# A change to a kernel

A Trainium2 kernel in raw Bass. Each change is traced through the code before it is run; then its result is given, and at the end why.

## The inputs

From the reference program:

~~~python
kernel_name = 'mk_conv_attn_hybrid_d2_conv_nchw128_r4_a0959e'
~~~

The reference program's inputs, by name, type and shape:

~~~text
x: float32 [32, 32, 16, 25]
L0_conv_A_learned: float32 [25, 25]
L0_conv_A_flat: float32 [25, 25]
L0_conv_A_intra: float32 [25, 25]
L0_conv_A_inter: float32 [25, 25]
L0_conv_Wgc: float32 [32, 32]
L0_conv_bn_gc: float32 [4, 32]
L0_conv_Wb1: float32 [8, 32]
L0_conv_bn_b1: float32 [4, 8]
L0_conv_Wt1: float32 [8, 8, 5]
L0_conv_bn_t1: float32 [4, 8]
L0_conv_Wb2: float32 [8, 32]
L0_conv_bn_b2: float32 [4, 8]
L0_conv_Wt2: float32 [8, 8, 5]
L0_conv_bn_t2: float32 [4, 8]
L0_conv_Wb3: float32 [8, 32]
L0_conv_bn_b3: float32 [4, 8]
L0_conv_bn_p3: float32 [4, 8]
L0_conv_Wb4: float32 [8, 32]
L0_conv_bn_b4: float32 [4, 8]
L1_attn_rotation_params: float32 [1024]
L1_attn_entangle_params: float32 [1024]
L1_attn_Wq: float32 [32, 32]
L1_attn_Wk: float32 [32, 32]
L1_attn_Wv: float32 [32, 32]
L1_ffn_W: float32 [32, 32]
L1_ffn_V: float32 [32, 32]
L1_ffn_gamma: float32 [32]
L1_ffn_beta: float32 [32]
~~~

## The kernel

This version passes the check below. Parts that the changes do not touch are left out, as marked.

~~~python
from contextlib import ExitStack
import numpy as np
import concourse.bass as bass
from concourse import mybir
F32 = mybir.dt.float32
BF16 = mybir.dt.bfloat16
I32 = mybir.dt.int32
ALU = mybir.AluOpType
ACT = mybir.ActivationFunctionType
B, C, T, V = 32, 32, 16, 25
N = T * V
NB = 4
G = B // NB
PAIRS = G // 2
P = NB * C
BR, CB, K = 4, C // 4, 5
CH = C // 2
TT, MT = 4, 100
# ... lines 19 to 29 left out
FULL = N // P
# ... lines 31 to 34 left out
RB = 8
EP = 3
# ... lines 37 to 51 left out
def build(nc, x_tok, x, consts, out):
    with ExitStack() as ctx:
        def sb(name, shape, dt=F32):
            return ctx.enter_context(nc.sbuf_tensor(name, shape, dt))
        def sem(name):
            return ctx.enter_context(nc.semaphore(name))
        cst = sb("cst", [P, ALL_W])
# ... lines 59 to 61 left out
        t0 = sb("t0", [P, G, N])
        vst = sb("vst", [P, G, TILES, C])
        vt = sb("vt", [P, G, P])
        kf, qf = (sb(name, [P, G, N]) for name in ("kf", "qf"))
        ek, eq = (sb(name, [P, G, N], BF16) for name in ("ek", "eq"))
        ul = sb("ul", [P, 2, L, G // 2, NC])
        yb = sb("yb", [P, L + 1, G, NC])
        ys, yd = (sb(name, [P, G, NC])[:, :, :] for name in ("ys", "yd"))
        outs = kf
# ... lines 71 to 78 stand in the diff
        stat = sb("stat", [P, G, 6])
        wc = sb("wc", [P, P])
        flag = sb("flag", [1, 1], I32)
        ps = ctx.enter_context(nc.psum_tensor("ps", [P, 8, 512], F32))
        sq = [sb(f"sq{h}", [P, N])[:, :] for h in range(2)]
# ... lines 84 to 103 left out
        rden = piece(N)
        es = piece(N)
        ep = piece(3 * N // 2, BF16).rearrange("p (s n) -> p s n", n=N)
# ... lines 107 to 115 left out
        bn_s2, bn_h2 = col(19, 3), col(22, 3)
        mv, tot, nvar, lnv, rsv, scl, shf, okc = (
# ... lines 118 to 132 stand in the diff
                             "k1_ready", "q1_ready", "k_squared", "q_copied", "v_done", "v_ready", "vt_ready", "e_done", "es_ready", "e_step",
                             "e_ready"))
        (s_done, st_done, e1_done, et_done, p_ready, pv_done, us_ready, spread_done, w2_done, rden_ready, nrm_ready, t1_ready) = (
            sem(n) for n in ("s_done", "st_done", "e1_done", "et_done", "p_ready", "pv_done", "us_ready", "spread_done", "w2_done",
                             "rden_ready", "nrm_ready", "t1_ready"))
        wc_done, wc_ready, centered2, cen_ready, sq2_ready, var2_done, ln2_ready, rs2_ready, wx_done, u2_ready, stat_ready = (
            sem(n) for n in ("wc_done", "wc_ready", "centered2", "cen_ready", "sq2_ready", "var2_done", "ln2_ready", "rs2_ready",
                             "wx_done", "u2_ready", "stat_ready"))
        log_ready = sem("log_ready")
        bn_c, bn_pe, bn_act, primed, cmp_c, cmp_pe, flag_ok, added = (
            sem(n) for n in ("bn_c", "bn_pe", "bn_act", "primed", "cmp_c", "cmp_pe", "flag_ok", "added"))
        start_ok = [sem("start_ok0"), sem("start_ok1")]
# ... lines 145 to 151 stand in the diff
        PRIMED = 3 * SLOT
        PRIME_ORDER = (0, 4, 1, 5, 2, 6)
        FILL_BANK, SMALL_BANK = 3, 7
        LAST_STEP_ADDS = L + 1
# ... lines 156 to 162 stand in the diff
            return ps[:, 4 * h + p // 3, SLOT * (p % 3):SLOT * (p % 3 + 1)]
        def seed_count(sweep, s):
            return s // 3 + 1 + (PLACES // 3 + 1) * sweep - 1 if sweep else (s - SKIP - 1) // 3 + 1
        def y_half(h, s):
# ... lines 167 to 173 stand in the diff
        def at(t, g):
            return t[:, bass.ds(g, 1), :].rearrange("p o n -> p (o n)")
        block = ctx.enter_context(nc.Block())
        @block.sync
        def _(sp):
# ... lines 179 to 203 stand in the diff
                for b in range(NB):
                    sp.dma_start(sums[C * b:C * b + C, :],
# ... lines 206 to 211 stand in the diff
                    for g in range(4 * h, 4 * h + 4, OUT_G):
                        sp.dma_start(out[g:g + OUT_G].rearrange("g p n -> p g n"),
                                     outs[:, g:g + OUT_G, :]).then_inc(out_done, 16)
                sp.wait_ge(out_done, 16 * (G // OUT_G) * sums)
            store_output(1)
            sp.wait_ge(flag_ok, 1)
            with sp.If(sp.value_load(flag[0:1, 0:1], min_val=0, max_val=1) != 0):
                store_output(2)
        @block.gpsimd
        def _(pool):
            fills = [(zp[h][:, o:o + PAD], 0.0) for h in range(2) for o in (0, PAD + N)]
            fills += [(t[:, :, :].rearrange("p g n -> p (g n)").bitcast(F32), TWO_ONES) for t in (ek, eq)]
            fills += [(vst[:, :, :, C - 1:C].rearrange("p g t o -> p (g t o)"), 1.0)]
            for n, (t, v) in enumerate(fills):
# ... lines 226 to 229 left out
            pool.wait_ge(early_in, 16)
            def square_parts(i):
# ... lines 232 to 238 stand in the diff
                pool.wait_ge(e_step, 3 * i + 2)
                nc.gpsimd.tensor_tensor(b, es, c_("third").to_broadcast([P, N]), ALU.mult).then_inc(e_step, 1)
                pool.wait_ge(e_step, 3 * i + 3)
                nc.gpsimd.tensor_tensor(f, es, b, ALU.add).then_inc(e_ready, 1)
            def tail_values(g):
                pool.wait_ge(v_ready, g + 1)
                nc.gpsimd.tensor_tensor(
# ... lines 246 to 264 stand in the diff
        @block.scalar
        def _(act):
            nc.scalar.preload_act_table_set("natural_log_exp_and_others")
            act.wait_ge(early_in, 16)
# ... lines 269 to 278 left out
            def y_relu(i):
                for par in range(2):
                    act.wait_ge(mixed, 2 * i + par + 1)
                    nc.scalar.activation(y4[par], ps[:, 2 * par + 1, 0:N], ACT.Relu, bias=bn_h2[:, S_GC:S_GC + 1],
                                         scale=bn_s2[:, S_GC:S_GC + 1]).then_inc(y_ready, 1)
# ... lines 284 to 286 left out
            def branches(i):
                for par in range(2):
# ... lines 289 to 294 stand in the diff
                    g = 2 * i + par
                    act.wait_ge(ts_ready, g + 1)
                    nc.scalar.activation(at(t0, g), ts[par], ACT.Relu,
                                         bias=bn_h2[:, S_POST:S_POST + 1]).then_inc(t0_ready, 1)
# ... lines 299 to 310 left out
            def kq_copies(i):
                for par in range(2):
                    g = 2 * i + par
                    act.wait_ge(kq_done, g + 1)
                    for dst, s, n, ready in ((kf, sqk, 4, k1_ready), (qf, sqq, 5, q1_ready)):
                        nc.scalar.copy(dst[:, g, :], ps[:, n + 2 * par, 0:N])
                        nc.scalar.activation(s[par], ps[:, n + 2 * par, 0:N], ACT.Square).then_inc(ready, 1)
            def v_copy(g, bank):
                act.wait_ge(v_done, g + 1)
                nc.scalar.copy(vst[:, g, :, 0:C - 1],
                               ps[:, bank, 0:TILES * C].rearrange("p (t c) -> p t c", c=C)[:, :, 0:C - 1]).then_inc(
# ... lines 322 to 325 left out
            def e_copy(i, par):
                act.wait_ge(e_done, 2 * i + par + 1)
                if i:
                    act.wait_ge(e_ready, i)
                lo, hi = 2 * C * par, 2 * C * (par + 1)
                nc.scalar.copy(es[lo:hi], ps[lo:hi, 5 + 2 * par, 0:N]).then_inc(es_ready, 1)
# ... lines 332 to 344 left out
            for i in range(PAIRS - 1):
# ... lines 346 to 353 left out
            def inner(g, q):
                act.wait_ge(s_done, FULL * g + q + 1)
                nc.scalar.activation(prob[g % 2][:, NB * q:NB * q + NB, :], ps[:, 0:NB, 0:N], ACT.Exp,
                                     scale=2.0).then_inc(e1_done, 1)
# ... lines 358 to 364 left out
                nc.scalar.activation(p, p, ACT.Exp).then_inc(p_ready, 1)
            def outer_tail(g):
# ... lines 367 to 375 stand in the diff
                    if g > 0:
                        act.wait_ge(u2_ready, g)
                    nc.scalar.activation(rs2, ps[:, bank, 0:N], ACT.Ln, bias=c_("eps")).then_inc(ln2_ready, 1)
# ... lines 379 to 389 stand in the diff
                    act.wait_ge(pv_done, g - 1)
                inner(g, 0)
# ... lines 392 to 401 stand in the diff
            squares(PAIRS - 1)
            inner(0, 0)
            inverse_roots(PAIRS - 1)
            inner(0, 1)
            outer(0, 0)
            kq_squares(PAIRS - 1)
            inner(0, 2)
            outer(0, 1)
            e_copies(PAIRS - 1)
            for g in range(1, G):
                weights(g)
# ... lines 413 to 426 stand in the diff
            nc.scalar.activation(rsv, lnv, ACT.Exp, scale=-0.5).then_inc(bn_act, 1)
            nc.scalar.preload_act_table_set("sigmoid_and_others")
            def step(h, sweep, s):
                nc.scalar.activation(y_half(h, s + 1), step_slot(h, place(sweep, s)), ACT.Sigmoid).then_inc(y_ok[h], 1)
            def steps(base):
                for s in range(L):
                    for h in range(2):
                        act.wait_ge(pre[h], base + s)
                        step(h, 1, s)
# ... lines 436 to 439 left out
            for s in range(SKIP + 1, L):
                for h in range(2):
                    act.wait_ge(pre[h], s - SKIP)
                    step(h, 0, s)
# ... lines 444 to 450 left out
        def _(dve):
# ... lines 452 to 456 left out
            dve.wait_ge(early_in, 16)
# ... lines 458 to 469 left out
            link(nc.vector.tensor_tensor(bn_s2, bn_s, c_("pass"), ALU.add))
# ... lines 471 to 477 left out
            def y_copy(i):
                for par in range(2):
                    dve.wait_ge(v_mixed, 2 * i + par + 1)
                    nc.vector.tensor_copy(y0[par], ps[:, 2 * par, 0:N]).then_inc(y0_ready, 1)
            def tap_inputs(i):
                for par in range(2):
                    g = 2 * i + par
                    z = zp[par]
                    dve.wait_ge(zp_ready, g + 1)
                    nc.vector.tensor_tensor(mx[par][64:96, :], z[64:96, PAD - V:PAD - V + N],
# ... lines 488 to 494 stand in the diff
                    mid = z[64:96, PAD:PAD + N]
                    nc.vector.tensor_tensor(mid, mid, mx[par][64:96, :], ALU.max).then_inc(pooled, 1)
            def add_x(i):
                for par in range(2):
                    dve.wait_ge(tapped, 2 * i + par + 1)
                    nc.vector.scalar_tensor_tensor(out=ts[par], in0=ps[:, 2 * par + 1, 0:N],
                                                   scalar=bn_s2[:, S_POST:S_POST + 1], in1=at(t0, 2 * i + par),
                                                   op0=ALU.mult, op1=ALU.add).then_inc(ts_ready, 1)
# ... lines 503 to 512 left out
            tap_inputs(0)
            dve.wait_ge(wc_done, 1)
            nc.vector.tensor_copy(wc[:, :], ps[:, 5, 0:P]).then_inc(wc_ready, 1)
            dve.wait_ge(x_in, 16)
            add_x(0)
            nc.vector.tensor_copy(
                last_row[:, :].rearrange("p (b c) -> p b c", b=NB),
# ... lines 520 to 522 left out
            nc.vector.tensor_tensor(rest[:, :], c_("ident"), last_row[:, :], ALU.subtract).then_inc(rows_ready, 1)
            for i in range(PAIRS - 1):
                y_copy(i + 1)
                norm(i)
                tap_inputs(i + 1)
                add_x(i + 1)
            norm(PAIRS - 1)
# ... lines 530 to 537 left out
                                      ps[:, 4 + 2 * par, 0:TILES * C].rearrange("p (t c) -> p t c", c=C)[
                                          :, :, 0:C - 1]).then_inc(v_ready, 1)
            dve.wait_ge(w2_made, 1)
# ... lines 541 to 560 stand in the diff
                    dve.wait_ge(var2_done, g)
# ... lines 562 to 568 stand in the diff
                    dve.wait_ge(t1_ready, g)
                nc.vector.tensor_tensor(nrm, ps[:, bank, 0:N], rden, ALU.mult).then_inc(nrm_ready, 1)
# ... lines 571 to 577 stand in the diff
                                        ps[:, bank, 0:N].rearrange("p (c s) -> p s c", s=L),
                                        rs2.rearrange("p (c s) -> p s c", s=L), ALU.mult).then_inc(u2_ready, 1)
            def stats(g):
                dve.wait_ge(u2_ready, g + 1)
                nc.vector.bn_stats(stat[:, g, :], ul[:, g // 4, :, g % 4, :]).then_inc(stat_ready, 1)
            for g in range(1, G):
                if g > 1:
# ... lines 585 to 606 stand in the diff
                link(ins, bn_c, bc)
            dve.wait_ge(stat_ready, G)
            blink(nc.vector.bn_aggr(mv, stat[:, :, :].rearrange("p g s -> p (g s)")))
# ... lines 610 to 674 left out
            with dve.If(dve.value_load(flag[0:1, 0:1], min_val=0, max_val=1) != 0):
# ... lines 676 to 683 left out
                dve.wait_ge(out_done, 16 * (G // OUT_G))
                add_residual(2 * L - SKIP + L * (NC - 2))
        @block.tensor
        def _(pe):
            mm_ = nc.tensor.matmul
            def warm():
                mm_(ps[0:PAD, 4, 0:PAD], zp[0][:, 0:PAD], zp[0][:, 0:PAD], start=True, stop=True)
# ... lines 691 to 694 left out
            mm_(ps[0:MT, 2, 0:MT], t2, dd, start=True, stop=True).then_inc(pe_c, 1)
# ... lines 696 to 698 left out
            mm_(ps[0:MT, 2, 0:MT], c_("intraT", MT), ia, start=True, stop=True).then_inc(pe_c, 1)
            mm_(ps[0:MT, 3, 0:MT], c_("interT", MT), ia, start=True, stop=True).then_inc(pe_c, 1)
# ... lines 701 to 703 left out
            mm_(ps[0:MT, 0, 0:MT], c_("flatT", MT), t2, start=True, stop=True).then_inc(pe_c, 1)
# ... lines 705 to 707 left out
            def mix_v(i):
                pe.wait_ge(x_tok_in, 16 * i + 16)
                for par in range(2):
# ... lines 711 to 714 left out
                    for tt in range(TT):
                        for h in range(2):
                            o = P * tt + NB * CH * h
                            last = mm_(ps[NB * CH * h:NB * CH * (h + 1), 2 * par, MT * tt:MT * tt + MT],
                                       xk[par][0:MT, o:o + NB * CH], mlo[:, h, :], start=True, stop=True,
                                       skip_group_check=True)
                    last.then_inc(v_mixed, 1)
            def mix_c(i):
                for par in range(2):
                    pe.wait_ge(y0_ready, 2 * i + par + 1)
                    if i > 0:
                        pe.wait_ge(ts_ready, 2 * i + par - 1)
                    mm_(ps[:, 2 * par + 1, 0:N], c_("mix"), y0[par], start=True, stop=True).then_inc(mixed, 1)
            def branches(i):
                for par in range(2):
                    pe.wait_ge(y_ready, 2 * i + par + 1)
                    mm_(ps[:, 2 * par, 0:N], c_("branch"), y4[par], start=True, stop=True).then_inc(branched, 1)
            def taps(i, pars=(0, 1)):
                for par in pars:
                    o = COLUMNS["taps"][0]
# ... lines 735 to 741 stand in the diff
                    pe.wait_ge(plain_ready, 2 * i + par + 1)
                    mm_(ps[:, 2 * par + 1, 0:N], c_("middle"), zp[par][:, PAD:PAD + N],
                        start=False, stop=True).then_inc(tapped, 1)
            def center(i):
                for par in range(2):
                    g = 2 * i + par
                    pe.wait_ge(t0_ready, g + 1)
                    if i > 0:
                        pe.wait_ge(k1_ready, g - 1)
                    mm_(ps[:, 4 + 2 * par, 0:N], c_("center"), at(t0, g), start=True, stop=True).then_inc(centered, 1)
            def variance(i):
                for par in range(2):
# ... lines 754 to 757 left out
                    mm_(ps[:, 5 + 2 * par, 0:N], c_("mean"), sq[par], start=True, stop=True).then_inc(var_done, 1)
            def project_kq(i):
                for par in range(2):
                    pe.wait_ge(xl_ready, 2 * i + par + 1)
                    mm_(ps[:, 4 + 2 * par, 0:N], aq[:, 1, :], xl[par], start=True, stop=True)
                    mm_(ps[:, 5 + 2 * par, 0:N], aq[:, 0, :], xl[par], start=True, stop=True).then_inc(kq_done, 1)
            def value_products(g, bank):
                for k in range(FULL):
                    mm_(ps[:, bank, P * k:P * k + P], xl[g % 2][:, P * k:P * k + P], c_("ident"),
                        start=True, stop=True, skip_group_check=True)
                for b in range(NB):
                    last = mm_(ps[C * b:C * b + C, bank, P * FULL:P * FULL + C], xl[g % 2][:, N - C:N],
                               c_("ident")[:, C * b:C * b + C], start=True, stop=True, skip_group_check=True)
                last.then_inc(v_done, 1)
# ... lines 772 to 774 left out
            def entropies(i):
                pe.wait_ge(q1_ready, 2 * i + 2)
                for par in range(2):
                    for n, s in enumerate((sqk, sqq)):
                        o = 2 * C * par + C * n
                        last = mm_(ps[o:o + C, 5 + 2 * par, 0:N], c_("sel"), s[par], start=True, stop=True,
                                   skip_group_check=True)
                    last.then_inc(e_done, 1)
            def project_v(i):
                for par in range(2):
# ... lines 785 to 788 left out
                    for n, s in enumerate((sqk, sqq)):
                        o = 2 * C * par + C * n
                        last = mm_(ps[o:o + C, 5 + 2 * par, 0:N], c_("sel"), s[par], start=True, stop=True,
                                   skip_group_check=True)
                    last.then_inc(e_done, 1)
            mix_v(0)
            pe.wait_ge(late_in, 16)
            mix_c(0)
            mm_(ps[:, 6, 0:P], c_("rotT"), c_("wqT"), start=True, stop=True).then_inc(pe_c, 1)
            mm_(ps[:, 7, 0:P], c_("entT"), c_("wkT"), start=True, stop=True).then_inc(pe_c, 1)
            mm_(ps[:, 5, 0:P], c_("center"), c_("wT"), start=True, stop=True).then_inc(wc_done, 1)
# ... lines 800 to 802 left out
            for i in range(PAIRS - 1):
# ... lines 804 to 812 left out
                entropies(i)
            def scores(g, q):
# ... lines 815 to 821 stand in the diff
                    mm_(ps[:, b, 0:N], kf[C * b:C * b + C, g, P * q:P * q + P], qf[C * b:C * b + C, g, :],
                        start=True, stop=False)
                for b in range(NB):
                    r = slice(C * b, C * b + 2 * EP)
                    last = mm_(ps[:, b, 0:N], ek[r, g, P * q:P * q + P], eq[r, g, :], start=False, stop=True)
                last.then_inc(s_done, 1)
            def tail_scores(g):
                if g > 0:
                    pe.wait_ge(et_done, g)
                for b in range(NB):
                    o = slice(C * b, C * b + C)
                    mm_(ps[o, TAIL_BANK, 0:N], kf[o, g, N - C:N], qf[o, g, :], start=True, stop=False,
                        skip_group_check=True)
                for b in range(NB):
                    r = slice(C * b, C * b + 2 * EP)
                    last = mm_(ps[C * b:C * b + C, TAIL_BANK, 0:N], ek[r, g, N - C:N], eq[r, g, :], start=False,
                               stop=True, skip_group_check=True)
                last.then_inc(st_done, 1)
            def products(g, k):
                if k == 0 and g > 0:
                    pe.wait_ge(us_ready, g)
                pe.wait_ge(p_ready, UNITS * g + k + 1)
                for b in range(NB):
                    mm_(ps[C * b:C * b + C, PV_BANK, 0:N], vst[:, g, NB * k + b, :], prob[g % 2][:, NB * k + b, :],
                        start=(k == 0), stop=False, skip_group_check=True)
            def tail_products(g):
                pe.wait_ge(vt_ready, g + 1)
                pe.wait_ge(p_ready, UNITS * (g + 1))
                mm_(ps[:, PV_BANK, 0:N], vt[:, g, :], prob[g % 2][:, TILES - 1, :], start=False, stop=True,
# ... lines 851 to 878 stand in the diff
            variance(PAIRS - 1)
            scores(0, 1)
            project_kq(PAIRS - 1)
            scores(0, 2)
            project_v(PAIRS - 1)
            scores(1, 0)
            pe.wait_ge(v_ready, G)
            tail_scores(0)
            pe.wait_ge(es_ready, G)
            pe.wait_ge(rows_ready, 2)
            mm_(ps[:, SUM_BANK, 0:P], rest[:, :], c_("wvT"), start=True, stop=True).then_inc(w2_made, 1)
            products(0, 0)
            pe.wait_ge(wc_ready, 1)
            for g in range(1, G):
                scores(g, 1)
                if g > 2:
                    variance2(g - 3)
# ... lines 896 to 928 stand in the diff
            def fill():
                mm_(ps[:, FILL_BANK, 0:FILL], ek[:, 0, 0:P], ek[:, 0, 0:FILL], start=True, stop=True)
            pe.wait_ge(bn_c, 2)
            mm_(ps[:, SMALL_BANK, 0:2], c_("avg4"), mv, start=True, stop=True).then_inc(bn_pe, 1)
            for bank in PRIME_ORDER:
                prime(bank)
            for _ in range(FILLS_FIRST):
                fill()
            def step(h, sweep, s):
                mm_(step_slot(h, place(sweep, s)), c_("vT"), y_half(h, s), start=False, stop=True,
                    skip_group_check=True).then_inc(pre[h], 1)
                fill()
            def steps(sweep):
                for s in range(L):
                    for h in range(2):
# ... lines 944 to 948 left out
                        step(h, 1, s)
            for s in range(SKIP + 1, L):
                for h in range(2):
                    pe.wait_ge(seeded[h], seed_count(0, s))
                    pe.wait_ge(y_ok[h], s - SKIP)
                    step(h, 0, s)
            steps(1)
            pe.wait_ge(cmp_c, 4)
            mm_(ps[0:1, SMALL_BANK, 0:1], okc, c_("ones")[:, 0:1], start=True, stop=True).then_inc(cmp_pe, 1)
# ... lines 958 to 967 left out
def _constants(i):
# ... lines 969 to 981 left out
    for j, name in enumerate(("bn_b1", "bn_b2", "bn_b3", "bn_b4")):
        bn[:, C * j:C * j + C, 1] = np.tile(i["L0_conv_" + name], (1, NB))
    for b in range(NB):
        for j, name in enumerate(("bn_t1", "bn_t2", "bn_p3")):
            bn[:, C * b + CB * j:C * b + CB * j + CB, 2] = i["L0_conv_" + name]
    for k, name in enumerate(("bn_g", "bn_b", "bn_m", "bn_v")):
# ... lines 988 to 992 left out
    r = np.arange(P)[:, None] % RB
# ... lines 994 to 1005 left out
    for b in range(NB):
# ... lines 1007 to 1009 left out
        for j, name in enumerate(("Wt1", "Wt2")):
            w = i["L0_conv_" + name]
            for k, d in enumerate(OUTER):
# ... lines 1013 to 1028 left out
    put("sel", _blocks(np.full((C, RB), -0.5, f), NB))
# ... lines 1030 to 1034 left out
def kernel(**inputs):
# ... lines 1036 to 1043 left out
    args = [nc.dram_tensor(k, a.shape, F32, kind="ExternalInput").ap() for k, a in arrays.items()]
    out = nc.dram_tensor("out", (G, P, N), F32, kind="ExternalOutput").ap()
# ... lines 1046 to 1048 left out
~~~

## The check

Each version is built for the chip and then run in the instruction-level simulator with its race detector on. The run must end, and the outputs must be finite and agree with the reference within bounds. A version can fail by a data race, a semaphore race, a deadlock, NaN or inf, wrong values, a read of memory that it has not written, or a refusal by the build. The simulator fills memory that was never written with NaN and refuses most reads of bytes that still belong to an earlier tile. The race detector takes semaphore waits and drains, with what follows from them, as order. Queue order serves between TensorE's matmuls and transposes, except in the row-tile case below; on another engine it does not order a compute instruction's write after an earlier compute instruction's read, whatever the distance. It also counts as data races, when nothing orders them, two engines on one PSUM bank and 32-partition quadrant, reads included; two matmuls from different row tiles of one tiling mode into one bank and quadrant; and two Pool instructions in which different Q7 cores both read or both write the same 16 partitions, the cores being counted from each operand's start partition. A wait on an engine's compute instruction covers its earlier compute instructions. Most reads of SBUF or PSUM bytes last written under another tensor's name are refused, padding included.

## Change 1, to the kernel above

~~~diff
--- before.py
+++ after.py
@@ -71,8 +71,9 @@
         arena = sb("arena", [P, ARENA])
         w2 = sb("w2", [P, P])
         last_row, rest = (sb(name, [P, P]) for name in ("last_row", "rest"))
-        us = sb("us", [P, N])
+        us = [sb(f"us{h}", [P, N]) for h in range(2)]
         sums = sb("sums", [P, N])
+        de = nc.dram_tensor("de", [PAIRS, P, N], BF16, kind="Internal").ap()
         scaled = nc.dram_tensor("scaled", [G, P, N], F32, kind="Internal").ap()
         prep = sb("prep", [P, 2 * P + 5 * MT])
         small = sb("small", [P, 64])
@@ -118,15 +119,16 @@
             col(25, 2), col(27, 2), *(col(n) for n in range(29, 35)))
         S_GC, S_Z, S_POST = 0, 1, 2
         plain_ready = sem("plain_ready")
-        early_in, late_in, x_tok_in, x_in, e_in, sums_out, sums_in, out_done = (
-            sem(n) for n in ("early_in", "late_in", "x_tok_in", "x_in", "e_in", "sums_out", "sums_in", "out_done"))
+        early_in, late_in, x_tok_in, x_in, e_out, sums_out, sums_in, out_done = (
+            sem(n) for n in ("early_in", "late_in", "x_tok_in", "x_in", "e_out", "sums_out", "sums_in", "out_done"))
+        e_in = [sem(f"e_in{i}") for i in range(PAIRS)]
         zeroed, abs_done, dve_c, act_c, pe_c, mlo_ready, prep_done, bn_ready, rows_ready, w2_made, w2_ready = (
             sem(n) for n in ("zeroed", "abs_done", "dve_c", "act_c", "pe_c", "mlo_ready", "prep_done", "bn_ready",
                              "rows_ready", "w2_made", "w2_ready"))
-        (v_mixed, y0_ready, mixed, y_ready, branched, zp_ready, mx_ready, u_ready, u_pool, pooled, tapped, ts_ready,
+        (v_mixed, y0_ready, mixed, y_ready, branched, zp_ready, mx_ready, u_ready, u_act, pooled, tapped, ts_ready,
          t0_ready) = (
             sem(n) for n in ("v_mixed", "y0_ready", "mixed", "y_ready", "branched", "zp_ready", "mx_ready",
-                             "u_ready", "u_pool", "pooled", "tapped", "ts_ready", "t0_ready"))
+                             "u_ready", "u_act", "pooled", "tapped", "ts_ready", "t0_ready"))
         (centered, sq_ready, var_done, ln_ready, rstd_ready, xl_ready, kq_done, k1_ready, q1_ready,
          k_squared, q_copied, v_done, v_ready, vt_ready, e_done, es_ready, e_step, e_ready) = (
             sem(n) for n in ("centered", "sq_ready", "var_done", "ln_ready", "rstd_ready", "xl_ready", "kq_done",
@@ -145,7 +147,7 @@
         seeded = [sem("seeded0"), sem("seeded1")]
         pre = [sem("pre0"), sem("pre1")]
         y_ok = [sem("y_ok0"), sem("y_ok1")]
-        E_LOADS = 2 * 2 * NB
+        E_LOADS = 2 * NB
         OUT_G = 2
         WARM_FIRST, WARM = 10, 2
         SLOT = HALF
@@ -156,7 +158,7 @@
         def by_step(t, s):
             return t[:, :, :].rearrange("p g (c s) -> p s (g c)", s=L)[:, bass.ds(s, 1), :].rearrange("p o n -> p (o n)")
         TAIL_BANK, PV_BANK, SUM_BANK, NORM_BANK = 4, 5, 6, 7
-        LAST_W2, LAST_WX, LAST_NORM = 0, {G - 2: 1, G - 1: 3}, 2
+        LAST_W2, LAST_WX, LAST_NORM = {G - 2: 0, G - 1: 1}, {G - 3: 3, G - 2: 0, G - 1: 5}, {G - 2: 2, G - 1: 4}
         def place(sweep, s):
             return s - SKIP - 1 if sweep == 0 else s % PLACES
         def step_slot(h, p):
@@ -167,7 +169,7 @@
             return yb[:, s, 4 * h:4 * h + 4, :].rearrange("p g c -> p (g c)")
         def apart(eng):
             eng.wait_ge(early_in, 16)
-        POOL_TAPS = (2, 3)
+        ACT_TAPS = (2, 3)
         def tap_input(par, j, k):
             o = PAD + V * OUTER[k] * (j + 1)
             return tap_in[par][j][C * k:C * k + C, :], zp[par][C * j:C * j + C, o:o + N]
@@ -179,25 +181,30 @@
             sp.dma_start(cst[:, LATE_W:], consts[:, LATE_W:]).then_inc(early_in, 16)
             def load_tokens(i):
                 sp.dma_start(xks[0:MT], x_tok[2 * i:2 * i + 2].rearrange("g p n -> p g n")).then_inc(x_tok_in, 16)
-            def spread_entropies(i):
+            def store_entropies(i):
                 sp.wait_ge(e_ready, i + 1)
-                for par in range(2):
-                    for n, dst in enumerate((ek, eq)):
-                        o = 2 * C * par + C * n
-                        for b in range(NB):
-                            sp.dma_start(dst[C * b + EP * n:C * b + EP * n + EP, 2 * i + par, :],
-                                         ep[o + RB * b:o + RB * b + EP, 2, :]).then_inc(e_in, 16)
+                sp.dma_start(de[i], ep[:, 2, :]).then_inc(e_out, 16)
+            def spread_entropies(i, n):
+                sp.wait_ge(e_out, 16 * (i + 1))
+                dst = (ek, eq)[n]
+                for b in range(NB):
+                    sp.dma_start(
+                        dst[C * b + EP * n:C * b + EP * n + EP, 2 * i:2 * i + 2, :],
+                        de[i].rearrange("(g m r) n -> r g m n", g=2, m=2)[
+                            RB * b:RB * b + EP, :, n, :]).then_inc(e_in[i], 16)
             load_tokens(0)
             sp.dma_start(cst[:, 0:LATE_W], consts[:, 0:LATE_W]).then_inc(late_in, 16)
             sp.dma_start(t0[:, :, :], x.rearrange("g p n -> p g n")).then_inc(x_in, 16)
             for i in range(PAIRS - 1):
                 sp.wait_ge(v_mixed, 2 * i + 2)
                 load_tokens(i + 1)
-            for i in range(PAIRS):
-                spread_entropies(i)
+            for i in range(PAIRS - 1):
+                store_entropies(i)
+                for n in range(2):
+                    spread_entropies(i, n)
             def spread_sums(g):
                 sp.wait_ge(us_ready, g + 1)
-                sp.dma_start(scaled[g], us[:, :]).then_inc(sums_out, 16)
+                sp.dma_start(scaled[g], us[g % 2][:, :]).then_inc(sums_out, 16)
                 sp.wait_ge(sums_out, 16 * (g + 1))
                 if g > 0:
                     sp.wait_ge(rden_ready, g)
@@ -206,6 +213,10 @@
                                  scaled[g, C * b + C - 1:C * b + C, :].partition_broadcast(C)).then_inc(sums_in, 16)
             for g in range(G - 2):
                 spread_sums(g)
+                if g == 0:
+                    store_entropies(PAIRS - 1)
+                elif g < 3:
+                    spread_entropies(PAIRS - 1, g - 1)
             def store_output(sums):
                 for h in range(2):
                     sp.wait_ge(added, LAST_STEP_ADDS * (sums - 1) + L + h)
@@ -232,7 +243,7 @@
                 a, b, f = (ep[:, s, :] for s in range(3))
                 pool.wait_ge(es_ready, 2 * i + 2)
                 if i:
-                    pool.wait_ge(e_in, 16 * E_LOADS * i)
+                    pool.wait_ge(e_out, 16 * i)
                 nc.gpsimd.tensor_tensor(a, es, c_("not_first").to_broadcast([P, N]), ALU.mult).then_inc(e_step, 1)
                 pool.wait_ge(e_step, 3 * i + 1)
                 nc.gpsimd.tensor_tensor(es, es, a, ALU.add).then_inc(e_step, 1)
@@ -246,19 +257,7 @@
                     vt[:, g, :].rearrange("p (b c) -> p b c", b=NB),
                     vst[:, g, TILES - 1:TILES, :].to_broadcast([P, NB, C]),
                     c_("tail_ones").rearrange("p (b c) -> p b c", b=NB), ALU.mult).then_inc(vt_ready, 1)
-            def tap_inputs(i):
-                if i > 1:
-                    pool.wait_ge(e_ready, i - 1)
-                for par in range(2):
-                    pool.wait_ge(zp_ready, 2 * i + par + 1)
-                    for k in POOL_TAPS:
-                        last = nc.gpsimd.tensor_copy(*tap_input(par, 1, k))
-                    last.then_inc(u_pool, 1)
-                pool.wait_ge(u_pool, 2 * i + 2)
-            tap_inputs(0)
             for i in range(PAIRS):
-                if i < PAIRS - 1:
-                    tap_inputs(i + 1)
                 for par in range(2):
                     tail_values(2 * i + par)
                 square_parts(i)
@@ -289,6 +288,10 @@
                     act.wait_ge(branched, 2 * i + par + 1)
                     z_part(par, 0, 96, ACT.Relu).then_inc(zp_ready, 1)
                 for par in range(2):
+                    act.wait_ge(zp_ready, 2 * i + par + 1)
+                    for k in ACT_TAPS:
+                        last = nc.scalar.copy(*tap_input(par, 1, k))
+                    last.then_inc(u_act, 1)
                     z_part(par, 96, P, ACT.Identity).then_inc(plain_ready, 1)
             def t_relu(i):
                 for par in range(2):
@@ -367,9 +370,12 @@
                 act.wait_ge(et_done, g + 1)
                 p = prob[g % 2][:, TILES - 1, :]
                 nc.scalar.activation(p, p, ACT.Exp).then_inc(p_ready, 1)
-            def norm2(g, step, bank=NORM_BANK):
+            def norm2(g, step):
+                bank = LAST_NORM.get(g, NORM_BANK)
                 if step == 0:
                     act.wait_ge(centered2, g + 1)
+                    if g > 0:
+                        act.wait_ge(var2_done, g)
                     nc.scalar.activation(sq2, ps[:, bank, 0:N], ACT.Square).then_inc(sq2_ready, 1)
                 elif step == 1:
                     act.wait_ge(var2_done, g + 1)
@@ -379,11 +385,11 @@
                 else:
                     act.wait_ge(ln2_ready, g + 1)
                     nc.scalar.activation(rs2, rs2, ACT.Exp, scale=-0.5).then_inc(rs2_ready, 1)
-            def last_reciprocals():
-                act.wait_ge(spread_done, 2)
-                act.wait_ge(nrm_ready, G - 1)
+            def last_reciprocals(g):
+                act.wait_ge(spread_done, g - G + 3)
+                act.wait_ge(nrm_ready, g)
                 nc.scalar.activation(rden, ps[:, SUM_BANK, 0:N], ACT.Ln).then_inc(log_ready, 1)
-                act.wait_ge(log_ready, 1)
+                act.wait_ge(log_ready, g - G + 3)
                 nc.scalar.activation(rden, rden, ACT.Exp, scale=-1.0).then_inc(rden_ready, 1)
             def weights(g):
                 if g > 1:
@@ -392,10 +398,10 @@
                 inner_tail(g - 1)
                 outer(g - 1, 2)
                 outer_tail(g - 1)
+                inner(g, 1)
                 if g > 2:
                     norm2(g - 3, 1)
                     norm2(g - 3, 2)
-                inner(g, 1)
                 outer(g, 0)
                 inner(g, 2)
                 outer(g, 1)
@@ -413,14 +419,16 @@
             inner_tail(G - 1)
             outer(G - 1, 2)
             outer_tail(G - 1)
+            last_reciprocals(G - 2)
+            norm2(G - 3, 0)
+            last_reciprocals(G - 1)
             for step in range(1, 3):
                 norm2(G - 3, step)
             norm2(G - 2, 0)
-            last_reciprocals()
-            for step in range(1, 3):
-                norm2(G - 2, step)
-            for step in range(3):
-                norm2(G - 1, step, LAST_NORM)
+            norm2(G - 1, 0)
+            for g in range(G - 2, G):
+                for step in range(1, 3):
+                    norm2(g, step)
             act.wait_ge(bn_c, 3)
             nc.scalar.activation(lnv, nvar, ACT.Ln, bias=c_("eps"), scale=-1.0).then_inc(bn_act, 1)
             act.wait_ge(bn_act, 1)
@@ -488,7 +496,7 @@
                                             z[64:96, PAD + V:PAD + V + N], ALU.max).then_inc(mx_ready, 1)
                     for j in range(2):
                         for k in range(len(OUTER)):
-                            if j == 0 or k not in POOL_TAPS:
+                            if j == 0 or k not in ACT_TAPS:
                                 last = nc.vector.tensor_copy(*tap_input(par, j, k))
                         last.then_inc(u_ready, 1)
                     dve.wait_ge(mx_ready, g + 1)
@@ -541,20 +549,15 @@
             nc.vector.tensor_copy(w2[:, :], ps[:, SUM_BANK, 0:P]).then_inc(w2_ready, 1)
             def unscaled(g):
                 dve.wait_ge(pv_done, g + 1)
-                if g > 0:
-                    dve.wait_ge(w2_done, g)
-                    if g < G - 1:
-                        dve.wait_ge(sums_out, 16 * g)
-                nc.vector.tensor_copy(us[:, :], ps[:, PV_BANK, 0:N]).then_inc(us_ready, 1)
+                if g > 1:
+                    dve.wait_ge(w2_done, g - 1)
+                    dve.wait_ge(sums_out, 16 * (g - 1))
+                nc.vector.tensor_copy(us[g % 2][:, :], ps[:, PV_BANK, 0:N]).then_inc(us_ready, 1)
             def reciprocals(g):
                 if g > 0:
                     dve.wait_ge(nrm_ready, g)
-                if g < G - 2:
-                    dve.wait_ge(sums_in, 16 * NB * (g + 1))
-                    nc.vector.reciprocal(rden, sums[:, :]).then_inc(rden_ready, 1)
-                else:
-                    dve.wait_ge(spread_done, 1)
-                    nc.vector.reciprocal(rden, ps[:, SUM_BANK, 0:N]).then_inc(rden_ready, 1)
+                dve.wait_ge(sums_in, 16 * NB * (g + 1))
+                nc.vector.reciprocal(rden, sums[:, :]).then_inc(rden_ready, 1)
             def squares2(g):
                 dve.wait_ge(centered2, g + 1)
                 if g > 0:
@@ -562,7 +565,8 @@
                 nc.vector.tensor_copy(sq2, ps[:, NORM_BANK, 0:N]).then_inc(cen_ready, 1)
                 dve.wait_ge(cen_ready, g + 1)
                 nc.vector.tensor_tensor(sq2, sq2, sq2, ALU.mult).then_inc(sq2_ready, 1)
-            def quotient(g, bank=SUM_BANK):
+            def quotient(g):
+                bank = LAST_W2.get(g, SUM_BANK)
                 dve.wait_ge(w2_done, g + 1)
                 dve.wait_ge(rden_ready, g + 1)
                 if g > 0:
@@ -571,7 +575,8 @@
             def residual(g):
                 dve.wait_ge(nrm_ready, g + 1)
                 nc.vector.tensor_tensor(at(t0, g), at(t0, g), nrm, ALU.add).then_inc(t1_ready, 1)
-            def project2(g, bank=NORM_BANK):
+            def project2(g):
+                bank = LAST_WX.get(g, NORM_BANK)
                 dve.wait_ge(wx_done, g + 1)
                 dve.wait_ge(rs2_ready, g + 1)
                 nc.vector.tensor_tensor(ul[:, g // 4, :, g % 4, :],
@@ -585,22 +590,21 @@
                     reciprocals(g - 2)
                     quotient(g - 2)
                     residual(g - 2)
+                unscaled(g - 1)
                 if g > 2:
                     project2(g - 3)
                     stats(g - 3)
-                unscaled(g - 1)
-                if g > 1:
+                if 1 < g < G - 1:
                     squares2(g - 2)
-            reciprocals(G - 2)
             quotient(G - 2)
             residual(G - 2)
+            unscaled(G - 1)
             project2(G - 3)
-            unscaled(G - 1)
             stats(G - 3)
-            quotient(G - 1, LAST_W2)
+            quotient(G - 1)
             residual(G - 1)
             for g in range(G - 2, G):
-                project2(g, LAST_WX[g])
+                project2(g)
                 stats(g)
             bc = [0]
             def blink(ins):
@@ -735,7 +739,7 @@
                     for j in range(2):
                         pe.wait_ge(u_ready, 2 * (2 * i + par) + j + 1)
                         if j:
-                            pe.wait_ge(u_pool, 2 * i + par + 1)
+                            pe.wait_ge(u_act, 2 * i + par + 1)
                         mm_(ps[:, 2 * par + 1, 0:N], cst[:, o + P * j:o + P * j + P], tap_in[par][j],
                             start=(j == 0), stop=False)
                     pe.wait_ge(pooled, 2 * i + par + 1)
@@ -815,7 +819,7 @@
                 if q == 0:
                     pe.wait_ge(k1_ready, g + 1)
                     pe.wait_ge(q1_ready, g + 1)
-                    pe.wait_ge(e_in, 16 * E_LOADS * (g // 2 + 1))
+                    pe.wait_ge(e_in[g // 2], 16 * E_LOADS)
                 if FULL * g + q:
                     pe.wait_ge(e1_done, FULL * g + q)
                 for b in range(NB):
@@ -851,28 +855,34 @@
                     skip_group_check=True).then_inc(pv_done, 1)
             def spread_sums(g):
                 pe.wait_ge(us_ready, g + 1)
-                pe.wait_ge(nrm_ready, g)
-                mm_(ps[:, SUM_BANK, 0:N], last_row[:, :], us[:, :], start=True, stop=True).then_inc(spread_done, 1)
-            def mix_values(g, bank=SUM_BANK):
+                pe.wait_ge(nrm_ready, G - 2)
+                if g == G - 1:
+                    pe.wait_ge(rden_ready, G - 1)
+                mm_(ps[:, SUM_BANK, 0:N], last_row[:, :], us[g % 2][:, :], start=True, stop=True).then_inc(spread_done, 1)
+            def mix_values(g):
                 if g == 0:
                     pe.wait_ge(w2_ready, 1)
-                elif g == G - 2:
-                    pe.wait_ge(rden_ready, g + 1)
-                elif bank == SUM_BANK:
+                elif g < G - 2:
                     pe.wait_ge(nrm_ready, g)
                 pe.wait_ge(us_ready, g + 1)
-                mm_(ps[:, bank, 0:N], w2[:, :], us[:, :], start=True, stop=True).then_inc(w2_done, 1)
-            def center2(g, bank=NORM_BANK):
+                mm_(ps[:, LAST_W2.get(g, SUM_BANK), 0:N], w2[:, :], us[g % 2][:, :], start=True,
+                    stop=True).then_inc(w2_done, 1)
+            def center2(g):
+                bank = LAST_NORM.get(g, NORM_BANK)
                 pe.wait_ge(t1_ready, g + 1)
                 if g > 0 and bank == NORM_BANK:
                     pe.wait_ge(u2_ready, g)
                 mm_(ps[:, bank, 0:N], c_("center"), t0[:, g, :], start=True, stop=True).then_inc(centered2, 1)
-            def variance2(g, bank=NORM_BANK):
+            def variance2(g):
+                bank = LAST_NORM.get(g, NORM_BANK)
                 pe.wait_ge(sq2_ready, g + 1)
                 mm_(ps[:, bank, 0:N], c_("mean"), sq2, start=True, stop=True).then_inc(var2_done, 1)
-            def project2(g, bank=NORM_BANK):
+            def project2(g):
+                bank = LAST_WX.get(g, NORM_BANK)
                 if bank == NORM_BANK:
                     pe.wait_ge(ln2_ready, g + 1)
+                elif g == G - 2:
+                    pe.wait_ge(nrm_ready, G - 1)
                 mm_(ps[:, bank, 0:N], wc[:, :], t0[:, g, :], start=True, stop=True).then_inc(wx_done, 1)
             center(PAIRS - 1)
             scores(0, 0)
@@ -896,33 +906,35 @@
                 products(g - 1, 1)
                 if g > 1:
                     mix_values(g - 2)
+                scores(g, 2)
                 if g > 2:
                     project2(g - 3)
-                scores(g, 2)
                 products(g - 1, 2)
                 tail_products(g - 1)
                 if g < G - 1:
                     scores(g + 1, 0)
-                tail_scores(g)
-                if g == G - 1:
-                    spread_sums(g - 1)
-                if g > 1:
-                    center2(g - 2)
-                products(g, 0)
-            variance2(G - 3)
+                    tail_scores(g)
+                    if g > 1:
+                        center2(g - 2)
+                    products(g, 0)
+            tail_scores(G - 1)
+            spread_sums(G - 2)
+            products(G - 1, 0)
             products(G - 1, 1)
             mix_values(G - 2)
-            project2(G - 3)
             products(G - 1, 2)
             tail_products(G - 1)
+            center2(G - 3)
+            spread_sums(G - 1)
+            mix_values(G - 1)
+            project2(G - 3)
+            variance2(G - 3)
             center2(G - 2)
-            spread_sums(G - 1)
-            mix_values(G - 1, LAST_W2)
+            center2(G - 1)
             variance2(G - 2)
-            project2(G - 2, LAST_WX[G - 2])
-            center2(G - 1, LAST_NORM)
-            variance2(G - 1, LAST_NORM)
-            project2(G - 1, LAST_WX[G - 1])
+            variance2(G - 1)
+            project2(G - 2)
+            project2(G - 1)
             def prime(bank):
                 mm_(ps[:, bank, 0:PRIMED], ek[:, 0, 0:P], ek[:, 0:2, :].rearrange("p b n -> p (b n)")[:, 0:PRIMED],
                     start=True, stop=True).then_inc(primed, 1)
~~~

### Trace

1. Hunks in order.
 - SBUF: `us` becomes two [128, 400] tensors. DRAM: `de` [4, 128, 400] BF16 is new.
 - Semaphores: `e_in` becomes four, `e_out` is new, `u_pool` becomes `u_act`. `E_LOADS` goes from 16 to 8.
 - `LAST_W2` = {6:0, 7:1}, `LAST_WX` = {5:3, 6:0, 7:5}, `LAST_NORM` = {6:2, 7:4}.
 - SP: entropies go ep → `de` → ek/eq; pair 3 is interleaved with the sums; `us[g % 2]`.
 - Pool: gates on `e_out`; its tap copies are removed.
 - ACT: tap copies added; `norm2` takes its bank from the table and waits on `var2_done`; two `last_reciprocals`; tail reordered.
 - DVE: `unscaled`, `reciprocals`, `quotient` and `project2` edited and reordered.
 - PE: waits, banks and tail order.

2. Entropy layout. A row of `de[i]` is 64·par + 32·n + 8·b + r. `"(g m r) n -> r g m n"` with g=m=2 gives r=32, and the slice `[RB*b:RB*b+EP, :, n, :]` is [3, 2, 400]. The destination `dst[...3 rows, 2*i:2*i+2, :]` has the same shape, and the rows equal the old `o + RB*b`. Both sides are BF16, so HWDGE need not cast.

3. Counts. A pair issues 2·4 = 8 DMAs, so `e_in[g // 2]` reaches 128 = 16·E_LOADS. This is the full count, so no partial completion satisfies it. `e_out` has one store in flight: spread(i) waits 16(i+1) before store(i+1). Is `de[i]` read before it lands? That same wait closes it.

4. Pool reuse of ep. Only slot 2 leaves on-chip, and `pool.wait_ge(e_out, 16 * i)` before the first write of pair i covers store i−1. The ek/eq fills precede the DMA writes: SP waited `e_ready`, a later Pool instruction.

5. SP order. `scores(6,0)`, issued in PE trip 5, needs `e_in[3]`, whose last half follows `spread_sums(2)`. That needs `us_ready` 3 and `rden_ready` 2, both from DVE trip 3. `store_entropies(3)` needs `e_ready` 4, and `es_ready` 8 precedes products(0,0). No cycle.

6. ACT taps. Each copy moves zp[32:64] to tap_in rows 64:96 or 96:128, legal 32-row operands, after `zp_ready` 2i+par+1. DVE still writes the other rows. PE waits `u_act` before the j=1 matmul.
 Is the next `z_part` ordered after the ACT reads, since ACT queue order does not serve? It waits `branched` for the next pair, and taps(i), having waited `u_act`, must already precede it because its middle matmul reads zp. The exact PE order lies in lines left out.

7. Removed Pool waits. `zp_ready`, `u_pool` and `e_ready` i−1 leave with the block. `tail_values(0)` reads the vst ones column filled by Pool; an incidental cover, the `u_pool` wait, is gone. Also, ACT now reads zp pads that Pool filled. Whether `zeroed` waits reach either point is in lines left out. The shown DVE taps read the same pads with only `zp_ready`, so an earlier wait must exist on some such chain. This remains unproved rather than shown faulty.

8. `us`. unscaled(g) waits `w2_done` g−1 and `sums_out` 16(g−1). g=2: mix_values(0) and store 0, the last readers of us[0]. g=7: `w2_done` 6 and `sums_out` 96, and SP makes exactly six stores. The PE `spread_sums(6)` reads us[0], never rewritten after g=6.

9. PE/DVE/ACT middle trip, g=6. variance2(3) precedes project2(3), which now follows scores(6,2). scores(6,2) needs inner(6,1), which ACT now issues before norm2(3,1). project2(3) needs `ln2_ready` 4, which needs `u2_ready` 3 from DVE trip 5, behind unscaled(4), which needs `pv_done` 5 from PE trip 5. center2(4) needs `u2_ready` 4, behind unscaled(5) with `pv_done` 6, issued before it. No cycle.

10. Last trip and sums bank. mix_values(5) writes bank 6, quotient(5) gives `nrm_ready` 6, and spread_sums(6) waits 6. last_reciprocals(6) waits `spread_done` 1 and `nrm_ready` 6, giving `rden_ready` 7. spread_sums(7) waits `rden_ready` 7, so ACT's read is over. last_reciprocals(7) waits `spread_done` 2, `nrm_ready` 7 and `log_ready` 2, giving 8. DVE's six increments of `rden_ready` precede ACT's through `nrm_ready` 6.

11. Does mix_values(6) hit bank 0 while ACT still reads scores(7,2)? products(7,1) before it waits for the outer(7,1) count, issued on ACT after inner(7,2), and a wait on an engine's compute instruction covers its earlier compute instructions. Closed.
 - Banks 1, 2, 3, 4: written after `p_ready` for outer_tail(7), later than the last inner and tail reads.
 - Bank 0 again, project2(6): waits `nrm_ready` 7, quotient(6)'s read.
 - Bank 5, project2(7): PE has waited `us_ready` 8.

12. Norm tail. norm2(5,0) uses bank 7 after `centered2` 6 and `var2_done` 5. PE project2(5) uses bank 3 and needs no `ln2_ready`; variance2(5) waits `sq2_ready` 6. norm2(6,0) needs `var2_done` 6; norm2(7,0) needs `centered2` 8 and `var2_done` 7.
 center2(7) needs residual(7), behind DVE project2(5), which needs `rs2_ready` 6 from variance2(5), already issued. norm2(7,1) waits `u2_ready` 7; project2(6) follows residual(7) and PE's project2(6). All advance. `sq2_ready` changes owner from DVE to ACT behind `var2_done` 5.

13. Afterwards, prime and fill rewrite the banks after `bn_c` 2, behind `stat_ready` 8 and every `u2_ready`. Bank 6's last ACT read is behind `rden_ready` 8 and quotient(7). The simple ring changes add 1,600 bytes and four semaphores.

14. Weighing. The riskiest visible access is the early bank 0 write, closed by `pe.wait_ge(p_ready, UNITS * g + k + 1)`. The residual doubt is a data race from the Pool fills of step 7, depending on unseen waits. No printed line yields a fault, so a pass is forecast.

Verdict before the run: it passes the check (chance of passing: 71 in 100).

### Result

The version passed the check.

## Why change 1 passed

A near version failed with a semaphore race:

~~~text
SemaphoreRace: PE (I-1654) waits for semaphore $105 e_in >= 128, which can be met by SP (I-65) (incremented it to 16), SP (I-66) (incremented it to 32), SP (I-67) (incremented it to 48), SP (I-68) (incremented it to 64), SP (I-70) (incremented it to 80), SP (I-71) (incremented it to 96), SP (I-72) (incremented it to 112), SP (I-73) (incremented it to 128) and also by SP (I-77) (incremented it to 144), SP (I-78) (incremented it to 160), SP (I-79) (incremented it to 176), SP (I-80) (incremented it to 192), SP (I-82) (incremented it to 208), SP (I-83) (incremented it to 224), SP (I-84) (incremented it to 240), SP (I-85) (incremented it to 256): on hardware the wait may pass after either.
~~~

From that version to this one (the hunks that bear on the fault; 13 others are left out):

~~~diff
--- before.py
+++ after.py
@@ -120,6 +120,7 @@
         S_GC, S_Z, S_POST = 0, 1, 2
         plain_ready = sem("plain_ready")
-        early_in, late_in, x_tok_in, x_in, e_in, e_out, sums_out, sums_in, out_done = (
-            sem(n) for n in ("early_in", "late_in", "x_tok_in", "x_in", "e_in", "e_out", "sums_out", "sums_in", "out_done"))
+        early_in, late_in, x_tok_in, x_in, e_out, sums_out, sums_in, out_done = (
+            sem(n) for n in ("early_in", "late_in", "x_tok_in", "x_in", "e_out", "sums_out", "sums_in", "out_done"))
+        e_in = [sem(f"e_in{i}") for i in range(PAIRS)]
         zeroed, abs_done, dve_c, act_c, pe_c, mlo_ready, prep_done, bn_ready, rows_ready, w2_made, w2_ready = (
             sem(n) for n in ("zeroed", "abs_done", "dve_c", "act_c", "pe_c", "mlo_ready", "prep_done", "bn_ready",
@@ -191,5 +192,5 @@
                         dst[C * b + EP * n:C * b + EP * n + EP, 2 * i:2 * i + 2, :],
                         de[i].rearrange("(g m r) n -> r g m n", g=2, m=2)[
-                            RB * b:RB * b + EP, :, n, :]).then_inc(e_in, 16)
+                            RB * b:RB * b + EP, :, n, :]).then_inc(e_in[i], 16)
             load_tokens(0)
             sp.dma_start(cst[:, 0:LATE_W], consts[:, 0:LATE_W]).then_inc(late_in, 16)
@@ -818,5 +820,5 @@
                     pe.wait_ge(k1_ready, g + 1)
                     pe.wait_ge(q1_ready, g + 1)
-                    pe.wait_ge(e_in, 16 * E_LOADS * (g // 2 + 1))
+                    pe.wait_ge(e_in[g // 2], 16 * E_LOADS)
                 if FULL * g + q:
                     pe.wait_ge(e1_done, FULL * g + q)
~~~

The easiest place to break was the entropy hand-over. In the old kernel one `e_in` counter was safe: Pool's `pool.wait_ge(e_in, 16 * E_LOADS * i)` came before pair i's `e_ready`, and SP waits `e_ready` before that pair's loads, so the pairs never overlapped. The change makes Pool wait `e_out` instead. SP then waits only `e_ready` and `e_out`, so it issues pair 1's spreads without having waited for pair 0's `e_in` increments.

`.then_inc(e_in[i], 16)` with `pe.wait_ge(e_in[g // 2], 16 * E_LOADS)` keeps it right. Each pair has 8 DMAs, 8 × 16 = 128, on its own semaphore, so 128 means exactly those eight.

The near version kept one `e_in`. Its message shows PE I-1654 waiting for >= 128, met by I-65 to I-73 (16 to 128, pair 0 by the counts) and also by I-77 to I-85 (144 to 256, pair 1). The message states the objection: on hardware the wait may pass after either group. The DMA skill page warns that DMAs in flight that share a semaphore can fill each other's count.

`e_out` stays single safely, since SP waits `e_out, 16 * (i + 1)` before the next store.

The trace in hindsight. Step 3 came nearest to deciding it: 8 × 16 = 128 recounts correctly and is the full count per pair. It did not say why the split was needed, namely that moving Pool's gate to `e_out` in step 4 leaves no wait for one pair's `e_in` increments before the next pair's spreads; step 14 named bank 0 as riskiest instead. Step 7's doubt over Pool's fills is settled for the checker by the pass, though its "an earlier wait must exist" was a guess. Step 6 leaned on PE order in left-out lines, and step 11 on the left-out head of `outer`.

To carry over. When a change moves the gate that kept successive groups of DMAs apart, check whether a semaphore shared by those groups can now be filled by the next one; each group that has a wait of its own and can be in flight together with another needs its own count.
